# A change to a kernel

A Trainium2 kernel in raw Bass. Each change is traced through the code before it is run; then its result is given, and at the end why.

## The inputs

From the reference program:

~~~python
kernel_name = 'mk_vit_tower_postln_d2_tok_img768_r4_195dc9'
~~~

The reference program's inputs, by name, type and shape:

~~~text
x: float32 [8, 3, 128, 128]
L0_tok_w_patch: float32 [768, 192]
L0_tok_b_patch: float32 [192]
L0_tok_g1: float32 [192]
L0_tok_beta1: float32 [192]
L0_tok_w_qkv: float32 [192, 2304]
L0_tok_w_out: float32 [768, 192]
L0_tok_b_out: float32 [192]
L0_tok_g2: float32 [192]
L0_tok_beta2: float32 [192]
L0_tok_w_ff1: float32 [192, 768]
L0_tok_b_ff1: float32 [768]
L0_tok_w_ff2: float32 [768, 192]
L0_tok_b_ff2: float32 [192]
L0_attn_wq: float32 [4, 192, 192]
L0_attn_wk: float32 [4, 192, 192]
L0_attn_wv: float32 [4, 192, 192]
L0_attn_wo: float32 [4, 192, 192]
L0_attn_w_gate: float32 [192, 768]
L0_attn_w_up: float32 [192, 768]
L0_ffn_v_w: float32 [192]
L0_ffn_v_b: float32 []
L0_ffn_gate_w: float32 [192, 8]
L0_ffn_gate_b: float32 [8]
L0_ffn_w1: float32 [8, 192, 768]
L0_ffn_b1: float32 [8, 768]
L0_ffn_w2: float32 [8, 768, 192]
L0_ffn_b2: float32 [8, 192]
L0_ffn_out_w: float32 [2, 192]
L0_ffn_out_b: float32 [192]
L0_ffn_bk_scale: float32 [192]
L1_attn_log_slope: float32 [12]
L1_attn_Wq: float32 [192, 192]
L1_attn_Wk: float32 [192, 192]
L1_attn_Wv: float32 [192, 192]
L1_attn_Wo: float32 [192, 192]
L1_attn_Wg1: float32 [192, 16]
L1_attn_Wg2: float32 [16, 192]
L1_attn_ln_w: float32 [192]
L1_attn_ln_b: float32 [192]
L1_ffn_moe0_W1: float32 [192, 768]
L1_ffn_moe0_b1: float32 [768]
L1_ffn_moe0_W2: float32 [768, 192]
L1_ffn_moe0_b2: float32 [192]
L1_ffn_A1_W: float32 [5, 192, 768]
L1_ffn_A1_b: float32 [5, 768]
L1_ffn_A2_W: float32 [5, 768, 192]
L1_ffn_A2_b: float32 [5, 192]
L1_ffn_G_W: float32 [6, 192, 2]
L1_ffn_mids: int32 [64]
~~~

## The kernel

This version passes the check below. Parts that the changes do not touch are left out, as marked.

~~~python
from contextlib import ExitStack
import numpy as np
import concourse.bass as bass
from concourse import mybir
F32 = mybir.dt.float32
I32 = mybir.dt.int32
F32R = mybir.dt.float32r
ALU = mybir.AluOpType
ACT = mybir.ActivationFunctionType
AX = mybir.AxisListType
P = 128
B, C, IMG, PATCH = 8, 3, 128, 16
GRID = IMG // PATCH
S = GRID * GRID
T = B * S
NT = T // P
D = 192
DB = D - P
CH = ((0, P), (P, DB))
H = 12
PAIRS = H // 2
DH0 = 64
DH = D // H
MLP = 768
NF = MLP // P
EA = 4
EM = 8
NCLS = 6
NC = NCLS * B
EPS = 1e-5
NEG = -1e30
QK = ((0, 0, P, 0), (1, 0, P, P), (0, P, DB, 2 * P), (1, P, DB, 2 * P + DB))
R_FF1, R_MOE, R_M0, R_A1, R_LNA, R_LNB = 0, NF, NF * 9, NF * 10, NF * 15, NF * 15 + 4
NROWS = R_LNB + 4
TURN_OF = {1: 1, 2: 2, 3: 4, 4: 7}
def vit_tower(nc, a, out):
    ctx = ExitStack()
    with ctx:
# ... lines 39 to 42 left out
        def carve(region):
            at = [0]
# ... lines 45 to 54 left out
        ps = ctx.enter_context(nc.psum_tensor("ps", [P, 8, 512], F32))
        ident = sb("ident", [P, P])
        tok = sb("tok", [P, NT, D])
        xn = sb("xn", [P, NT, D])
        xT = sb("xT", [P, 2, T])
# ... lines 60 to 68 left out
        parity = sb("parity", [P, 2])
# ... lines 70 to 82 left out
        wqkv = take(2, 3 * H * DH0)
# ... lines 84 to 103 left out
        kbdB = take(B, 2, S)
        vbd = take(2, NT, PAIRS, 2, 2 * DH + 1)
        qm = take(2, B, 2, S)
# ... lines 107 to 111 left out
        oT1 = take(2, T)
        fT = take(EA, 2, T)
# ... lines 114 to 117 left out
        rawg = takew(2, 2, MLP)
# ... lines 119 to 121 left out
        w2s = takew(NSLOT, NF, D)
        m0w2 = takew(NF, D)
        HALF = 2 * 12 * D
        wguT, wT, woT = [], [], []
        for g in range(2):
            taket = carve(turned[:, g * HALF:(g + 1) * HALF])
            for take_one, n in ((wguT, 2 * 2 * D), (wT, 2 * 3 * D), (woT, 2 * D)):
                for e in range(2):
                    v = taket(n)
                    take_one.append(v.rearrange("p (c n) -> p c n", c=2))
# ... lines 132 to 138 stand in the diff
        w1x = [Split(halves[:, w_at[k]:w_at[k] + 3 * MLP], MLP) for k in (1, 0)]
        xs0 = Split(halves[:, HALF:HALF + 4 * T], T, True)
        wqkx = Split(halves[:, 0:HALF], 2 * H * DH0)
# ... lines 142 to 147 left out
        wqk3 = take(2, 2 * D)
        wvo3 = take(2, 2, D)
        wg1 = take(2, 16)
# ... lines 151 to 153 left out
        a1w = take(5, 2, MLP)
        a2w = take(5, NF, D)
        take = carve(turned[:, xs_at:])
        km3 = take(2, B, 2, S)
        q3 = take(B, 4, S)
        q3b = take(B, 2, S)
# ... lines 160 to 172 left out
        gw = take(2, EM)
        gwc = take(2, NCLS, 2)
        vw = take(2, 1)
# ... lines 176 to 188 left out
        xcls = take(2, NC)
# ... lines 190 to 194 left out
        xg = cmp.rearrange("p a b c -> p (a b c)")[:, 0:4 * NC].rearrange("p (a b c) -> p a b c", a=2, b=2)
        ones = ceq.rearrange("p a b c -> p (a b c)")[:, 0:P]
# ... lines 197 to 209 left out
        names = """wpatch_in rows_in bcast_in wqkv_in wout_in ff_in raw_in rawg_in small_in
# ... lines 211 to 213 left out
            wt_mm wt_act wt_dve
            var_ready rstd_ready ln_done xT_mm xT_act xT_dve
            q0_mm k0_mm v0_mm q0_done k0_done v0_done s0_mm sub0 exp0 p0_done t0_mm pT0_done
            pv0_mm oT0_done zeros_made
            tok_mm tok_done bias_added
            mixer_left h_mm h_act y_mm y_half y_done
            qk1_mm qk1_dve qk1_act v1_mm v1_done s1_mm s1_read sub1 exp1 t1_mm pT1_done pv1_mm o1_done
            ot1_mm ot1_done wo1_mm fT_act fT_dve gu_mm silu_done
            lg_mm lg_sub lg_exp comb_done combT_mm combT_done v_mm chain_in feat_out extra_mm extra_done
            gate1_mm gate1_done gate3_mm gate3_done q3_mm q3_done k3_done v3_mm v3_done km_done
# ... lines 224 to 230 stand in the diff
        w2_in = [sem(f"w2_in{i}") for i in range(NSLOT)]
        def col(i):
            return colc[:, i:i + 1]
        def two(bank):
            return ps[:, bank:bank + 2, 0:2 * D]
        def two_t(bank, i):
            return ps[:, bank + i // 2, (i % 2) * D:(i % 2) * D + D]
# ... lines 238 to 248 left out
        def _(sp):
# ... lines 250 to 307 left out
            sp.wait_ge(s["wt_mm"], EA)
            load(m0w2, a["m0w2"].rearrange("(f p) n -> p f n", p=P), "m0_in")
            for e in range(EM):
# ... lines 311 to 313 left out
                for r0, n, at in ((0, P, slice(0, P)), (P, DB, slice(0, DB)), (P, DB, slice(DB, P))):
                    sp.dma_start(w1s[at, k, min(r0, 1)], a["w1"][e, r0:r0 + n]).then_inc(w1_in[k], 16)
# ... lines 316 to 318 left out
                if e == NSLOT - 1:
                    sp.wait_ge(s["gu_mm"], NT)
                    sp.wait_ge(s["silu_done"], NT)
                    sp.wait_ge(s["ln_done"], 3 * NT)
# ... lines 323 to 327 left out
            for b in range(B):
                sp.wait_ge(s["fin_ready"], b // 2 + 1)
                r = S * (b % 2)
                sp.dma_start(o3[b, NCLS:S, :], xn[r + NCLS:r + S, b // 2, :]).then_inc(s["out_done"], 16)
            sp.wait_ge(s["fin_ready"], NT + 1)
            sp.dma_start(o3[:, 0:NCLS, :].rearrange("b i d -> i b d"), clsx[0:NC, :]).then_inc(s["out_done"], 16)
            sp.wait_ge(s["out_done"], 16 * (B + 1))
        @block.gpsimd
        def _(pool):
            steps = [0]
            def link(ins):
                steps[0] += 1
                ins.then_inc(s["pool_step"], 1)
                pool.wait_ge(s["pool_step"], steps[0])
            told = {}
            def tell(ins, name):
                told[name] = told.get(name, 0) + 1
                ins.then_inc(s[name], 1)
                pool.wait_ge(s[name], told[name])
# ... lines 347 to 349 left out
            tell(pool.memset(rowc[:, :], 0.0), "rows_zero")
# ... lines 351 to 353 left out
            for h in range(2):
                r = slice(64 * h, 64 * h + 64)
# ... lines 356 to 362 left out
            link(pool.memset(alt, -1.0))
# ... lines 364 to 369 stand in the diff
                    ins = pool.memset(qbd[64 * h:64 * h + 64, k, :, 1 - h, :], 0.0)
                    if (k, h) != (1, 1):
                        link(ins)
            tell(ins, "zeros_made")
            lns = [0]
            def rsqrt(g, rows=P, n=2):
                lns[0] += 1
                i = slice(2 * g, 2 * g + n)
                pool.wait_ge(s["var_ready"], lns[0])
                link(pool.tensor_scalar(rstd[0:rows, i], mv[0:rows, i, 1], EPS, None, ALU.add))
                tell(pool.tensor_tensor(rstd[0:rows, i], rstd[0:rows, i], neghalf[0:rows, i], ALU.pow), "rstd_ready")
# ... lines 381 to 383 left out
            def add_bias(name, n):
                pool.wait_ge(s["ln_done"], NT * n)
# ... lines 386 to 389 left out
                tell(ins, "bias_added")
# ... lines 391 to 393 left out
            for c, (r0, n) in enumerate(CH):
                for e in range(EA):
# ... lines 396 to 403 stand in the diff
            for k in range(2):
                for im in range(2):
                    r = slice(64 * im, 64 * im + 64)
# ... lines 407 to 409 left out
            tell(ins, "zeros_made")
            pool.wait_ge(s["decay_exp"], 1)
            for h in range(2):
                r = slice(64 * h, 64 * h + 64)
# ... lines 414 to 417 left out
            tell(ins, "decay_done")
            norm()
# ... lines 420 to 425 stand in the diff
            for k in range(2):
                pool.dma_start(frow[k:k + 1].rearrange("o (b n) -> o b n", n=S), chF[:, k, :]).then_inc(s["chF_in"], 16)
# ... lines 428 to 433 stand in the diff
            for i in range(NT):
                ins = pool.tensor_tensor(xn[:, i, :], xn[:, i, :], bc["ln_b"][:, :], ALU.add)
            tell(ins, "bias_added")
# ... lines 437 to 439 left out
            tell(pool.memset(hmix, 0.0), "zeros_made")
            norm()
            rsqrt(0, NC, 1)
        @block.scalar
        def _(act):
# ... lines 445 to 447 left out
            def weights_high(w, raw_w, second=None):
# ... lines 449 to 451 left out
                act.activation(w.both, raw_w[:, 1, 0:w.high.shape[1]], ACT.Copy).then_inc(s["wx_hi"], 1)
            def tokens_out(n, x, bank, norm=None):
# ... lines 454 to 459 left out
                out_of(xT[:, 0, :], ps[:, bank, :], 0).then_inc(s["xT_act"], 1)
                out_of(x.high, ps[:, bank, :], 0).then_inc(s["xs_hiA"], 1)
                act.wait_ge(s["xT_dve"], n)
                out_of(x.both, ps[:, bank + 1, :], 1).then_inc(s["xs_hi"], 1)
            act.wait_ge(s["wqkv_in"], 16)
            weights_high(wqkx, wqkv, s["wqkvB_in"])
            def turned_weights(e):
# ... lines 467 to 470 left out
                act.activation(wguT[e][:, 0, :], ps[:, 4, 0:2 * D], ACT.Copy).then_inc(s["wt_act"], 1)
            act.wait_ge(s["colc_done"], 1)
            tokens_out(1, xs0, 6, norm=0)
            def exp0(hp):
                act.wait_ge(s["sub0"], hp + 1)
                act.activation(p0[:, hp % 2], p0[:, hp % 2], ACT.Exp, scale=DH0 ** -0.5).then_inc(s["exp0"], 1)
# ... lines 477 to 514 left out
            def hidden(dst, bias0, func, tiles=range(NF)):
                for f in tiles:
                    bank = jobs[0] % 4
                    jobs[0] += 1
                    act.wait_ge(s["h_mm"], jobs[0])
                    act.activation(dst[:, f, :], ps[:, bank, :], func, bias=col(bias0 + f)).then_inc(s["h_act"], 1)
# ... lines 521 to 524 left out
            act.activation(xT[:, 0, :], ps[:, 6, :], ACT.Copy).then_inc(s["xT_act"], 1)
# ... lines 526 to 560 left out
            def w1_high(e):
                act.wait_ge(w1_in[e % NSLOT], 48 * (e // NSLOT + 1))
                if e >= 2:
                    act.wait_ge(s["h_mm"], NF * e)
                act.activation(w1x[e % 2].high, w1s[:, e % NSLOT, 0], ACT.Copy)
                act.activation(w1x[e % 2].both, w1s[:, e % NSLOT, 1], ACT.Copy).then_inc(s["w1_hi"], 1)
# ... lines 567 to 571 left out
            for n in range(N1 + 2):
# ... lines 573 to 582 left out
                if t == 1 and e >= 1:
                    act.wait_ge(s["wo1_mm"], 2 * e - 1)
                    act.activation(fT[:, e - 1, 0, :], ps[:, 2, :], ACT.Copy).then_inc(s["fT_act"], 1)
                if n in (N1 - 3, N1 - 2):
                    act.wait_ge(s["v1_mm"], 2 * EA)
                    w1_high(n - (N1 - 3))
            for i in range(NT):
                act.wait_ge(s["gu_mm"], i + 1)
                act.activation(gsb[:, i, :], ps[:, 3 + i, 0:D], ACT.Silu).then_inc(s["silu_done"], 1)
# ... lines 592 to 601 left out
            act.activation(xT[:, 0, :], ps[:, 0, :], ACT.Copy).then_inc(s["xT_act"], 1)
# ... lines 603 to 636 left out
            act.activation(xT[:, 0, :], ps[:, 6, :], ACT.Copy).then_inc(s["xT_act"], 1)
# ... lines 638 to 647 left out
        def _(dve):
            steps = [0]
            def link(ins):
                steps[0] += 1
                ins.then_inc(s["dve_step"], 1)
                dve.wait_ge(s["dve_step"], steps[0])
# ... lines 654 to 660 left out
            link(dve.tensor_scalar(parity[:, 0:1], parity[:, 1:2], -1.0, 1.0, ALU.mult, ALU.add))
# ... lines 662 to 665 left out
            def weights_low(w, raw_w, n):
# ... lines 667 to 670 left out
                dve.tensor_tensor(w.both[DB:P], raw_w[DB:P, 1, 0:k], w.both[DB:P].bitcast(F32),
                                  ALU.subtract).then_inc(s["wx_lo"], 1)
            def tokens_low(x, n):
                dve.wait_ge(s["xs_hiA"], n)
# ... lines 675 to 681 stand in the diff
            def moments(src, g, rows=P, n=2):
                tiles = range(2 * g, 2 * g + n)
# ... lines 684 to 692 left out
            def centre(src, dst, g, rows=P, n=2, done="ln_done"):
                deviation()
                for i in range(2 * g, 2 * g + n):
                    dve.tensor_scalar(dst(i), src(i), mv[0:rows, i, 0:1], rstd[0:rows, i:i + 1],
                                      ALU.subtract, ALU.mult).then_inc(s[done], 1)
# ... lines 698 to 700 left out
            for j in range(2):
                dve.wait_ge(s["patch_mm"], j + 1)
                ins = dve.tensor_tensor(tok[:, 2 * j:2 * j + 2, :],
                                        ps[:, 6 + j, 0:2 * D].rearrange("p (a b) -> p a b", a=2),
                                        bc["b_patch"][:, :].unsqueeze(1).to_broadcast([P, 2, D]), ALU.add)
# ... lines 706 to 710 left out
            for h in range(2):
                r = slice(64 * h, 64 * h + 64)
# ... lines 713 to 715 left out
                centre(of(tok), of(xn), g)
            def turned_weights(e):
# ... lines 718 to 726 stand in the diff
                dve.wait_ge(s["k0_mm"], hp + 1)
                if hp >= 2:
                    dve.wait_ge(s["s0_mm"], hp - 1)
                dve.tensor_copy(kT0[:, hp % 2, :], ps[:, 1, :]).then_inc(s["k0_done"], 1)
            def softmax0_in(hp):
# ... lines 732 to 735 left out
                sc = ps[:, 3 + k, :].rearrange("p (b j) -> p b j", b=B)
                link(dve.tensor_reduce(mx0[:, 0, :], sc, AX.X, ALU.max))
                dve.tensor_tensor(p0[:, k], sc, mx0[:, 0, :].unsqueeze(2).to_broadcast([P, B, S]),
                                  ALU.subtract).then_inc(s["sub0"], 1)
            def softmax0_out(hp):
# ... lines 741 to 744 left out
                dve.tensor_tensor(p0[:, k], p0[:, k], mx0[:, 1, :].unsqueeze(2).to_broadcast([P, B, S]),
                                  ALU.mult).then_inc(s["p0_done"], 1)
# ... lines 747 to 761 left out
            def residual(bank, g):
                toks[0] += 1
                dve.wait_ge(s["tok_mm"], toks[0])
                dve.tensor_tensor(tok2[:, g], tok2[:, g], ps[:, bank + g, 0:2 * D], ALU.add).then_inc(s["tok_done"], 1)
# ... lines 766 to 768 left out
            for g in range(2):
                residual(6, g)
                moments(of(tok), g)
# ... lines 772 to 778 stand in the diff
            residual(6, 0)
            turned_weights(2)
# ... lines 781 to 783 left out
            dve.tensor_copy(xT[0:DB, 1, :], ps[0:DB, 7, :]).then_inc(s["xT_dve"], 1)
            def q_out(e):
                for c, (r0, n) in enumerate(CH):
                    dve.wait_ge(s["qk1_mm"], 3 * e + 2 * c + 1)
# ... lines 788 to 796 stand in the diff
                dve.wait_ge(s["s1_mm"], n + 1)
                if n >= 2:
                    dve.wait_ge(s["t1_mm"], n - 1)
                pk = p1[:, k].rearrange("p a m j -> p (a m) j")
                for m in range(2):
                    ins = dve.scalar_tensor_tensor(
                        p1[:, k, :, m, :], ps[:, 3 + 2 * k + m, 0:PAIRS * S].rearrange("p (a j) -> p a j", a=PAIRS),
                        DH ** -0.5, causal[:, :].unsqueeze(1).to_broadcast([P, PAIRS, S]), ALU.mult, ALU.add)
# ... lines 805 to 807 left out
                dve.tensor_tensor(pk, pk, mx1[:, k, :].unsqueeze(2).to_broadcast([P, 2 * PAIRS, S]),
# ... lines 809 to 822 left out
            def oT_out(q):
# ... lines 824 to 826 left out
                at = 256 * (q % 2)
# ... lines 828 to 840 left out
            for n in range(N1 + 3):
# ... lines 842 to 847 left out
                elif t == NT - 1 and e < EA - 1:
# ... lines 849 to 853 left out
                elif t == 2 and e >= 1:
                    if e == EA:
# ... lines 856 to 862 stand in the diff
                for i in (2 * g, 2 * g + 1):
                    dve.wait_ge(s["silu_done"], i + 1)
                    ins = dve.tensor_tensor(gsb[:, i, :], gsb[:, i, :], ps[:, 3 + i, D:2 * D], ALU.mult)
# ... lines 866 to 871 left out
            centre(of(tok), of(xn), 0)
# ... lines 873 to 879 stand in the diff
            link(dve.tensor_scalar(vrow, ps[0:1, 4, :], vb[0:1], 3.0, ALU.add, ALU.min))
# ... lines 881 to 883 left out
            dve.wait_ge(s["lg_mm"], 1)
            gb = gateb[:, :].unsqueeze(1).to_broadcast([P, NT, EM])
            link(dve.tensor_tensor(lg, ps[:, 5, 0:NT * EM].rearrange("p (a b) -> p a b", a=NT), gb, ALU.add))
            link(dve.tensor_reduce(lmx, lg, AX.X, ALU.max))
            dve.tensor_tensor(lg, lg, lmx.unsqueeze(2).to_broadcast([P, NT, EM]),
# ... lines 889 to 892 left out
            link(dve.tensor_tensor(pr, lg, lmx.unsqueeze(2).to_broadcast([P, NT, EM]), ALU.mult))
# ... lines 894 to 907 left out
            dve.tensor_tensor(comb, comb, lmx.unsqueeze(2).to_broadcast([P, NT, EM]),
                              ALU.mult).then_inc(s["comb_done"], 1)
# ... lines 910 to 921 left out
            def chains_end():
                dve.tensor_tensor(chS[:, :, 0], chS[:, :, 0], alt, ALU.mult).then_inc(s["chain_in"], 1)
# ... lines 924 to 972 left out
            dve.tensor_copy(xT[0:DB, 1, :], ps[0:DB, 1, :]).then_inc(s["xT_dve"], 1)
# ... lines 974 to 992 left out
            for g in range(2):
                dve.wait_ge(s["pv3_mm"], g + 1)
                og = pairs_of(gate3)[:, g]
                dve.tensor_tensor(og, og, ps[:, 4 + g, 0:2 * D], ALU.mult).then_inc(s["og_done"], 1)
            dve.wait_ge(s["xT_mm"], 6)
            dve.tensor_copy(xT[0:DB, 1, :], ps[0:DB, 7, :]).then_inc(s["xT_dve"], 1)
# ... lines 999 to 1005 left out
            def joined(g):
                deviation()
                for i in (2 * g, 2 * g + 1):
                    ins = dve.scalar_tensor_tensor(tok[:, i, :], tok[:, i, :], rstd[:, i:i + 1], xn[:, i, :],
                                                   ALU.mult, ALU.add)
# ... lines 1011 to 1020 left out
                moments(of(tok), g)
# ... lines 1022 to 1041 stand in the diff
            cl = ps[:, 4, 0:2 * NC].rearrange("p (q n) -> p q n", q=2)
            link(dve.tensor_copy(cls_l, cl))
            link(dve.tensor_tensor(cls_s, cls_l[:, 0, :], cls_l[:, 1, :], ALU.max))
            dve.tensor_tensor(cls_l, cls_l, cls_s.unsqueeze(1).to_broadcast([P, 2, NC]),
# ... lines 1046 to 1049 left out
            link(dve.tensor_tensor(cls_l, cls_l, cls_s.unsqueeze(1).to_broadcast([P, 2, NC]), ALU.mult))
            dve.tensor_tensor(cls_m[:, 0, :], cls_l[:, 0, :], cls_l[:, 1, :], ALU.is_gt)
            link(dve.tensor_tensor(cls_m[:, 1, :], cls_l[:, 1, :], cls_l[:, 0, :], ALU.is_gt))
            for i in range(NCLS):
                n = slice(i * B, (i + 1) * B)
# ... lines 1055 to 1087 left out
        def _(pe):
            def mm(o, l, r, start, stop):
                return pe.matmul(o, l, r, start=start, stop=stop)
            def tr(o, i):
                k = i.shape[0]
                return pe.transpose(o, i, ident[0:k, 0:k])
# ... lines 1094 to 1111 left out
            tr(ps[:, 1, 0:NROWS], rowc[0:NROWS, :]).then_inc(s["colc_mm"], 1)
            def turn_weights(e):
# ... lines 1114 to 1116 left out
                if e >= 1:
                    pe.wait_ge(s["wt_act"], e)
                    pe.wait_ge(s["wt_dve"], e)
                for oc, (o0, on) in enumerate(CH):
                    for m in range(3):
                        for ic, (i0, n) in enumerate(CH):
                            bank, at = ((2 if ic else 0), QK[2 * oc + m][3]) if m < 2 else (1, ic * D + o0)
                            tr(ps[0:n, bank, at:at + on], raw[0:on, oc, e, m, i0:i0 + n])
# ... lines 1125 to 1133 stand in the diff
                    pe.matmul(ps[:, bank, 0:P], ident[:, :], ident[:, :], start=True, stop=True)
            def turn_tokens(x, n, normed=None, bank=6, twice=False, halves=None):
                for i in range(NT):
                    if halves:
                        pe.wait_ge(s[halves], i // 2 + 1)
                    if normed:
                        pe.wait_ge(s["ln_done"], NT * (normed - 1) + i + 1)
                    for c, (r0, rn) in enumerate(CH):
                        ins = tr(ps[0:rn, bank + c, i * P:(i + 1) * P], x[:, i, r0:r0 + rn])
                    if twice:
                        ins = mm(ps[DB:P, bank + 1, i * P:(i + 1) * P], x[:, i, P:D], ident[:, :], True, True)
                ins.then_inc(s["xT_mm"], 1)
            def xT_ready(n):
                pe.wait_ge(s["xT_act"], n)
                pe.wait_ge(s["xT_dve"], n)
# ... lines 1149 to 1154 left out
            def split_product(o, w, n, x, turn=0):
                if turn:
                    pe.wait_ge(s["xs_hi"], turn)
                mm(o, w.high[:, n], x.high, True, False)
                mm(o, w.low[:, n], x.high, False, False)
                mm(o, w.both[:, n], x.both, False, False)
# ... lines 1161 to 1174 stand in the diff
                for m, (made, read) in enumerate((("q0_mm", "q0_done"), ("k0_mm", "k0_done"))):
                    if hp >= 1:
                        pe.wait_ge(s[read], hp)
                    at = m * H * DH0 + hp * P
                    split_product(ps[:, m, :], wqkx, slice(at, at + P), xs0,
                                  turn=int(hp == 0 and m == 0)).then_inc(s[made], 1)
            def scores0(hp):
# ... lines 1182 to 1186 left out
                for b in range(B):
# ... lines 1188 to 1190 left out
            def turn0(hp):
# ... lines 1192 to 1195 left out
                for i in range(NT):
                    ins = tr(ps[:, 5, i * P:(i + 1) * P], p0[:, k, 2 * i:2 * i + 2, :].rearrange("p b j -> p (b j)"))
                ins.then_inc(s["t0_mm"], 1)
            def values0(hp):
# ... lines 1200 to 1204 left out
                for b in range(B):
                    r = slice(64 * (b % 2), 64 * (b % 2) + 64)
                    for h in range(2):
                        ins = mm(ps[64 * h:64 * h + 64, 6 + b % 2, b // 2 * S:(b // 2 + 1) * S],
# ... lines 1209 to 1214 stand in the diff
            scores0(0)
            for hp in range(PAIRS):
# ... lines 1217 to 1237 left out
            pe.wait_ge(s["wt_dve"], 2)
            jobs = [0]
            def up(w, x, tiles=range(NF), turn=0):
                for f in tiles:
                    if jobs[0] >= 4:
                        pe.wait_ge(s["h_act"], jobs[0] - 3)
                    split_product(ps[:, jobs[0] % 4, :], w, slice(f * P, (f + 1) * P), x,
                                  turn if f == 0 else 0).then_inc(s["h_mm"], 1)
                    jobs[0] += 1
# ... lines 1247 to 1256 left out
            up(wffx, xs0, turn=2)
            pe.wait_ge(s["h_act"], jobs[0])
            for i in range(NT):
                for f in range(NF):
                    ins = mm(two_t(6, i), ffh[:, f, i * P:(i + 1) * P], wff2[:, f, :], f == 0, f == NF - 1)
# ... lines 1262 to 1266 left out
            turn_tokens(tok, 3)
            xT_ready(3)
# ... lines 1269 to 1288 stand in the diff
                if t == 0:
                    pe.wait_ge(s["qk1_dve"], 2 * e + 2)
# ... lines 1291 to 1294 left out
                    pe.wait_ge(s["s1_read"], n - 1)
                for m in range(2):
# ... lines 1297 to 1304 stand in the diff
                if n >= 1:
                    pe.wait_ge(s["pT1_done"], n)
                for p in range(PAIRS):
                    ins = tr(ps[:, p // 3, (p % 3) * P:(p % 3 + 1) * P], p1[:, n % 2, p].rearrange("p m j -> p (m j)"))
# ... lines 1309 to 1320 left out
            def turn_o(n):
# ... lines 1322 to 1324 left out
                if n % NT == 0 and n >= NT:
                    pe.wait_ge(s["fT_dve"], n // NT)
                for m in range(2):
                    at = (2 * (n % 2) + m) * P
                    ins = tr(ps[0:96, 2, at:at + P], o1[:, n % 2, m].rearrange("p a d -> p (a d)"))
                ins.then_inc(s["ot1_mm"], 1)
            def join(e, c):
                if c == 0:
                    pe.wait_ge(s["ot1_done"], 2 * e + 2)
# ... lines 1334 to 1349 stand in the diff
            for n in range(N1):
                e, t = divmod(n, NT)
# ... lines 1352 to 1358 left out
                else:
                    if t < NT - 1:
                        scores1(n + 1)
                    elif e < EA - 1:
# ... lines 1363 to 1366 left out
                turn1(n)
                if t == 0 and e >= 1:
# ... lines 1369 to 1375 stand in the diff
            gate_up(0, first)
            values1(N1 - 1)
            turn_o(N1 - 2)
            gate_up(1, first)
            turn_o(N1 - 1)
            gate_up(2, first)
# ... lines 1382 to 1412 stand in the diff
                        ins = tr(ps[0:EM, 6, i * P:(i + 1) * P], comb[:, i, :])
                    ins.then_inc(s["combT_mm"], 1)
                if e == EM - 1:
                    pe.wait_ge(s["chF_in"], 32)
                    pe.wait_ge(s["y_done"], EM - 2)
                    for i in range(NT):
                        mm(two_t(6, i), combT[0:EM, i * P:(i + 1) * P], b2m[0:EM], True, False)
                        ins = mm(two_t(6, i), frow[:, i * P:(i + 1) * P], ow3[0:3], False, True)
                    ins.then_inc(s["extra_mm"], 1)
                if e >= 1:
# ... lines 1423 to 1429 left out
                    pe.wait_ge(s["h_act"], NF * (d + 2))
# ... lines 1431 to 1433 left out
            turn_tokens(xn, 5, 4, bank=0)
            xT_ready(5)
# ... lines 1436 to 1450 stand in the diff
            pe.wait_ge(s["v3_done"], 2)
            def values3(t):
                pe.wait_ge(s["e3_done"], t + 1)
                for m in range(2):
                    for p in range(PAIRS):
                        at = t % 2 * D + p * 2 * DH
                        ins = mm(ps[64 * m:64 * m + 64, 4 + t // 2, at:at + 2 * DH], E3[t // 2][:, t % 2, p, m, :],
                                 vbd3[:, 2 * t + m, p].rearrange("p h d -> p (h d)"), True, True)
                return ins
            for t in range(NT):
                if t >= 2:
                    pe.wait_ge(s["e3_done"], t - 1)
                for m in range(2):
# ... lines 1464 to 1471 stand in the diff
                    for i in range(NT):
                        ins = mm(two_t(6, i), g1T[:, i * P:(i + 1) * P], wg2, True, True)
# ... lines 1474 to 1479 left out
            turn_tokens(gate3, 6, halves="og_done")
# ... lines 1481 to 1487 stand in the diff
            turn_tokens(xn, 7, 5, bank=0, twice=True)
            xT_ready(7)
            def cls(c, n):
# ... lines 1491 to 1502 stand in the diff
            pe.wait_ge(s["wx_lo"], 3)
# ... lines 1504 to 1510 stand in the diff
                class_hidden(x + 1)
                up(wm0x, xs, range(3 + x, 4 + x))
# ... lines 1513 to 1517 left out
            for c, (r0, n) in enumerate(CH):
                ins = tr(ps[0:NC, 2, r0:r0 + n], cls(c, n))
            ins.then_inc(s["clsx_mm"], 1)
            pe.wait_ge(s["hmix_done"], 1)
            for x in range(5):
                for f in range(NF):
# ... lines 1524 to 1557 left out
~~~

## The check

Each version is built for the chip and then run in the instruction-level simulator with its race detector on. The run must end, and the outputs must be finite and agree with the reference within bounds. A version can fail by a data race, a semaphore race, a deadlock, NaN or inf, wrong values, a read of memory that it has not written, or a refusal by the build. The simulator fills memory that was never written with NaN and refuses most reads of bytes that still belong to an earlier tile. The race detector takes semaphore waits and drains, with what follows from them, as order. Queue order serves between TensorE's matmuls and transposes, except in the row-tile case below; on another engine it does not order a compute instruction's write after an earlier compute instruction's read, whatever the distance. It also counts as data races, when nothing orders them, two engines on one PSUM bank and 32-partition quadrant, reads included; two matmuls from different row tiles of one tiling mode into one bank and quadrant; and two Pool instructions in which different Q7 cores both read or both write the same 16 partitions, the cores being counted from each operand's start partition. A wait on an engine's compute instruction covers its earlier compute instructions. Most reads of SBUF or PSUM bytes last written under another tensor's name are refused, padding included.

## Change 1, to the kernel above

~~~diff
--- before.py
+++ after.py
@@ -132,7 +132,7 @@
         class Split:
             def __init__(self, v, n, tokens=False):
                 self.high, self.low, self.both = (v[:, k * n:(k + 1) * n] for k in range(3))
-                self.lowB = v[0:DB, 3 * n:4 * n] if tokens else None
+                self.lowB = v[:, 3 * n:4 * n] if tokens else None
         halves = nc.alloc_sbuf_tensor_at("halves", [P, 9216], F32R, offset=turned_at)
         xs_at, w_at = HALF - D * 4, (4 * 2 * D, HALF + 4 * 2 * D)
         xs = Split(halves[:, xs_at:xs_at + 4 * T], T, True)
@@ -224,7 +224,7 @@
             e3_mm e3_done pv3_mm og_done decay_exp decay_done dist_ready
             xg_done cl_mm cl_sub cl_exp mcls_done hc_mm hc_add hc_done hmix_done cls_mm clsx_mm
             w1_hi w1_lo xs_hiA xs_hi xs_lo wx_hiA wx_hi wx_lo wqkvB_in bpatch_in
-            fin_ready dve_step pool_step """.split()
+            fin_ready pad_made dve_step pool_step """.split()
         s = {n: sem(n) for n in names}
         x_in = [sem(f"x_in{i}") for i in range(C)]
         w1_in = [sem(f"w1_in{i}") for i in range(NSLOT)]
@@ -364,6 +364,10 @@
             link(pool.memset(alt.rearrange("p (n c) -> p n c", c=2)[:, :, 0], 1.0))
             link(pool.memset(frow, 1.0))
             tell(pool.memset(mcls, 0.0), "consts_made")
+            for v in (wqkv[DB:P, 1, 2 * H * DH0:], gw[DB:P, 1, :], vw[DB:P, 1, :], gwc[DB:P, 1, :, :],
+                      wqk3[DB:P, 1, :], wvo3[DB:P, 0, 1, :], wvo3[DB:P, 1, 1, :]):
+                link(pool.memset(v, 0.0))
+            tell(pool.memset(wg1[DB:P, 1, :], 0.0), "pad_made")
             pool.wait_ge(s["patch_mm"], 2)
             for k in range(2):
                 for h in range(2):
@@ -396,8 +400,14 @@
                     ins = pool.tensor_copy(rawo[0:n, c, e].rearrange("p h (a d) -> p h a d", a=PAIRS),
                                            raw[0:n, c, e, 3, :].rearrange("p (a h d) -> p h a d", a=PAIRS, h=2))
             tell(ins, "rawo_done")
+            pool.wait_ge(s["k0_mm"], PAIRS)
+            link(pool.memset(wT[0][DB:P, 1, :], 0.0))
+            tell(pool.memset(wT[1][DB:P, 1, :], 0.0), "pad_made")
             norm()
             add_bias("b_ff2", 2)
+            pool.wait_ge(s["h_mm"], NF)
+            link(pool.memset(wT[2][DB:P, 1, :], 0.0))
+            tell(pool.memset(wT[3][DB:P, 1, :], 0.0), "pad_made")
             link(pool.memset(kbd, 0.0))
             link(pool.memset(kbdB, 0.0))
             link(pool.memset(vbd, 0.0))
@@ -420,6 +430,10 @@
             pool.wait_ge(s["chain_in"], 1)
             pool.dma_start(chA[0:8], vrow.rearrange("o (b n) -> o b n", n=S)).then_inc(s["rowmv_in"], 16)
             pool.dma_start(chA[8:16], vrev.rearrange("o (b n) -> o b n", n=S)).then_inc(s["rowmv_in"], 16)
+            pool.wait_ge(s["gu_mm"], NT)
+            pool.wait_ge(s["silu_done"], NT)
+            pool.wait_ge(s["ln_done"], 3 * NT)
+            tell(pool.memset(a1w[DB:P, :, 1, :], 0.0), "pad_made")
             pool.wait_ge(s["chain_in"], 2)
             pool.dma_start(chE, chS[8:16]).then_inc(s["chE_in"], 16)
             pool.wait_ge(s["feat_out"], 1)
@@ -428,6 +442,7 @@
             pool.wait_ge(s["h_mm"], NF * EM)
             link(pool.memset(q3, 0.0))
             link(pool.memset(q3b, 0.0))
+            link(pool.memset(km3[DB:P, 1], 0.0))
             tell(pool.memset(vbd3, 0.0), "zeros_made")
             norm()
             pool.wait_ge(s["xT_mm"], 5)
@@ -675,7 +690,7 @@
                 dve.wait_ge(s["xT_dve"], TURN_OF[n])
                 dve.tensor_tensor(x.low, xT[:, 0, :], x.high.bitcast(F32), ALU.subtract)
                 dve.wait_ge(s["xs_hi"], n)
-                dve.tensor_tensor(x.lowB, xT[0:DB, 1, :], x.both[0:DB].bitcast(F32),
+                dve.tensor_tensor(x.lowB, xT[:, 1, :], x.both.bitcast(F32),
                                   ALU.subtract).then_inc(s["xs_lo"], 1)
             weights_low(wqkx, wqkv, 1)
             lns = [0]
@@ -718,9 +733,10 @@
                 dve.wait_ge(s["wt_mm"], e + 1)
                 dve.tensor_copy(wT[e][0:DB, 1, 0:2 * D], ps[0:DB, 2, 0:2 * D])
                 dve.tensor_copy(woT[e][0:96, :, :], ps[0:96, 3, 0:2 * D].rearrange("p (a b) -> p a b", a=2))
-                dve.tensor_copy(wguT[e][0:DB, 1, :], ps[0:DB, 5, 0:2 * D]).then_inc(s["wt_dve"], 1)
+                r = slice(DB * (e % 2), DB * (e % 2) + DB)
+                dve.tensor_copy(wguT[e - e % 2][r, 1, :], ps[r, 5, 0:2 * D]).then_inc(s["wt_dve"], 1)
             dve.wait_ge(s["xT_mm"], 1)
-            dve.tensor_scalar(xT[0:DB, 1, :], ps[0:DB, 7, :], col(R_LNB)[0:DB], col(R_LNB + 1)[0:DB],
+            dve.tensor_scalar(xT[:, 1, :], ps[:, 7, :], col(R_LNB), col(R_LNB + 1),
                               ALU.mult, ALU.add).then_inc(s["xT_dve"], 1)
             tokens_low(xs0, 1)
             def k0_out(hp):
@@ -772,7 +788,7 @@
                 centre(of(tok), of(xn), g)
                 turned_weights(g)
             dve.wait_ge(s["xT_mm"], 2)
-            dve.tensor_scalar(xT[0:DB, 1, :], ps[0:DB, 7, :], col(R_LNB + 2)[0:DB], col(R_LNB + 3)[0:DB],
+            dve.tensor_scalar(xT[:, 1, :], ps[:, 7, :], col(R_LNB + 2), col(R_LNB + 3),
                               ALU.mult, ALU.add).then_inc(s["xT_dve"], 1)
             tokens_low(xs0, 2)
             dve.wait_ge(s["bias_added"], 2)
@@ -788,9 +804,9 @@
                     if c == 0 and e >= 1:
                         dve.wait_ge(s["s1_mm"], NT * e)
                     for h in range(2):
-                        ins = dve.tensor_scalar(qm[0:n, c, :, h, :],
-                                                ps[0:n, 3 + 2 * c, :].rearrange("p (b i) -> p b i", b=B),
-                                                parity[0:n, h:h + 1], None, ALU.mult)
+                        ins = dve.tensor_scalar(qm[:, c, :, h, :],
+                                                ps[:, 3 + 2 * c, :].rearrange("p (b i) -> p b i", b=B),
+                                                parity[:, h:h + 1], None, ALU.mult)
                     ins.then_inc(s["qk1_dve"], 1)
             def softmax1_in(n):
                 k = n % 2
@@ -856,7 +872,8 @@
                         w1_low(0)
                         w1_low(1)
                     dve.wait_ge(s["wo1_mm"], 2 * e)
-                    dve.tensor_copy(fT[0:DB, e - 1, 1, :], ps[0:DB, 2, :]).then_inc(s["fT_dve"], 1)
+                    r = slice(DB * ((e - 1) % 2), DB * ((e - 1) % 2) + DB)
+                    dve.tensor_copy(fT[r, (e - 1) // 2 * 2, 1, :], ps[r, 2, :]).then_inc(s["fT_dve"], 1)
                 elif t == 3 and n < N1:
                     oT_out(2 * e)
             def gated(g):
@@ -873,7 +890,7 @@
             moments(of(tok), 1)
             centre(of(tok), of(xn), 1)
             dve.wait_ge(s["xT_mm"], 4)
-            dve.tensor_copy(xT[0:DB, 1, :], ps[0:DB, 1, :]).then_inc(s["xT_dve"], 1)
+            dve.tensor_copy(xT[:, 1, :], ps[:, 1, :]).then_inc(s["xT_dve"], 1)
             tokens_low(xs, 3)
             dve.wait_ge(s["small_in"], 16 * 13)
             dve.wait_ge(s["v_mm"], 1)
@@ -1022,20 +1039,20 @@
             for g in range(2):
                 centre(of(tok), of(xn), g)
             dve.wait_ge(s["xT_mm"], 7)
-            dve.tensor_copy(xT[0:DB, 1, :], ps[0:DB, 1, :]).then_inc(s["xT_dve"], 1)
+            dve.tensor_copy(xT[:, 1, :], ps[:, 1, :]).then_inc(s["xT_dve"], 1)
             dve.wait_ge(s["xT_act"], 7)
             dve.wait_ge(s["xT_dve"], 7)
             for c, (r0, n) in enumerate(CH):
-                ins = dve.tensor_copy(xcls[0:n, c, :].rearrange("p (i b) -> p i b", i=NCLS),
-                                      xT[0:n, c, :].rearrange("p (b n) -> p n b", n=S)[:, 0:NCLS, :])
+                ins = dve.tensor_copy(xcls[:, c, :].rearrange("p (i b) -> p i b", i=NCLS),
+                                      xT[:, c, :].rearrange("p (b n) -> p n b", n=S)[:, 0:NCLS, :])
             ins.then_inc(s["xcls_done"], 1)
             dve.wait_ge(s["xcls_done"], 1)
             dve.memset(ones, 1.0)
             for c, (r0, n) in enumerate(CH):
                 for q in range(2):
-                    ins = dve.tensor_tensor(xg[0:n, c, q, :].rearrange("p (i b) -> p i b", i=NCLS),
-                                            xcls[0:n, c, :].rearrange("p (i b) -> p i b", i=NCLS),
-                                            gwc[0:n, c, :, q:q + 1].to_broadcast([n, NCLS, B]), ALU.mult)
+                    ins = dve.tensor_tensor(xg[:, c, q, :].rearrange("p (i b) -> p i b", i=NCLS),
+                                            xcls[:, c, :].rearrange("p (i b) -> p i b", i=NCLS),
+                                            gwc[:, c, :, q:q + 1].to_broadcast([P, NCLS, B]), ALU.mult)
             ins.then_inc(s["xg_done"], 1)
             tokens_low(xs, 4)
             dve.wait_ge(s["cl_mm"], 1)
@@ -1125,9 +1142,13 @@
                     for h in range(2):
                         tr(ps[0:96, 3, h * D + o0:h * D + o0 + on], rawo[0:on, oc, e, h, :])
                     for m in range(2):
-                        for ic, (i0, n) in enumerate(CH):
-                            ins = tr(ps[0:n, 4 + ic, m * D + o0:m * D + o0 + on],
-                                     rawg[0:on, oc, m, e * D + i0:e * D + i0 + n])
+                        at = m * D + o0
+                        tr(ps[:, 4, at:at + on], rawg[0:on, oc, m, e * D:e * D + P])
+                        tail = rawg[0:on, oc, m, e * D + P:e * D + D]
+                        if e % 2 == 0:
+                            ins = tr(ps[0:DB, 5, at:at + on], tail)
+                        else:
+                            ins = mm(ps[DB:P, 5, at:at + on], tail, ident[0:on, 0:on], True, True)
                 ins.then_inc(s["wt_mm"], 1)
             def keep_busy(n, bank):
                 for _ in range(n):
@@ -1161,14 +1182,14 @@
                 if turn:
                     pe.wait_ge(s["xs_lo"], turn)
                 mm(o, w.high[:, n], x.low, False, False)
-                return mm(o, w.both[0:DB, n], x.lowB, False, True)
+                return mm(o, w.both[:, n], x.lowB, False, True)
             def values_in0(hp):
                 if hp >= 1:
                     pe.wait_ge(s["v0_done"], hp)
                 at = 2 * H * DH0 + hp * P
                 for i in range(NT):
                     for c, (r0, n) in enumerate(CH):
-                        ins = mm(ps[:, 2, i * P:(i + 1) * P], xT[0:n, c, i * P:(i + 1) * P], wqkv[0:n, c, at:at + P],
+                        ins = mm(ps[:, 2, i * P:(i + 1) * P], xT[:, c, i * P:(i + 1) * P], wqkv[:, c, at:at + P],
                                  c == 0, c == 1)
                 ins.then_inc(s["v0_mm"], 1)
             def project0(hp):
@@ -1209,6 +1230,7 @@
                                  v0[r, k, b // 2, 64 * h:64 * h + 64],
                                  pT0[r, k, b // 2, 64 * h:64 * h + 64], True, True)
                 ins.then_inc(s["pv0_mm"], 1)
+            pe.wait_ge(s["pad_made"], 1)
             values_in0(0)
             pe.wait_ge(s["wx_lo"], 1)
             project0(0)
@@ -1269,20 +1291,21 @@
             pe.wait_ge(s["wt_act"], 4)
             pe.wait_ge(s["wt_dve"], 4)
             pe.nop().then_inc(s["mixer_left"], 1)
+            pe.wait_ge(s["pad_made"], 3)
             def project1(e):
                 for x in range(3):
                     if x == 2 and e >= 1:
                         pe.wait_ge(s["s1_read"], NT * e)
                     for k, (k0, kn) in enumerate(CH):
-                        ins = mm(ps[:, 3 + x, :], wT[e][0:kn, k, x * P:(x + 1) * P], xT[0:kn, k, :], k == 0, k == 1)
+                        ins = mm(ps[:, 3 + x, :], wT[e][:, k, x * P:(x + 1) * P], xT[:, k, :], k == 0, k == 1)
                     ins.then_inc(s["qk1_mm"], 1)
             def values_in(e):
                 for j in range(2):
                     for m in range(2):
                         i = 2 * j + m
                         for k, (k0, kn) in enumerate(CH):
-                            ins = mm(ps[:, 5 + j, m * D:m * D + D], xT[0:kn, k, i * P:(i + 1) * P],
-                                     wT[e][0:kn, k, 2 * D:3 * D], k == 0, k == 1)
+                            ins = mm(ps[:, 5 + j, m * D:m * D + D], xT[:, k, i * P:(i + 1) * P],
+                                     wT[e][:, k, 2 * D:3 * D], k == 0, k == 1)
                     ins.then_inc(s["v1_mm"], 1)
             def scores1(n):
                 e, t = divmod(n, NT)
@@ -1297,8 +1320,8 @@
                     b, bank = 2 * t + m, 3 + 2 * (n % 2) + m
                     mm(ps[:, bank, 0:4 * S], qm[:, 0, b].rearrange("p h i -> p (h i)"),
                        kbd[:, b].rearrange("p a j -> p (a j)"), True, True)
-                    ins = mm(ps[:, bank, 4 * S:6 * S], qm[0:DB, 1, b].rearrange("p h i -> p (h i)"),
-                             kbdB[0:DB, b].rearrange("p a j -> p (a j)"), True, True)
+                    ins = mm(ps[:, bank, 4 * S:6 * S], qm[:, 1, b].rearrange("p h i -> p (h i)"),
+                             kbdB[:, b].rearrange("p a j -> p (a j)"), True, True)
                 ins.then_inc(s["s1_mm"], 1)
             def turn1(n):
                 pe.wait_ge(s["exp1"], n + 1)
@@ -1334,16 +1357,15 @@
                 else:
                     pe.wait_ge(s["fT_act"], e + 1)
                 r0, n = CH[c]
+                at = DB * (e % 2) if c else 0
                 for h in range(2):
-                    ins = mm(ps[0:n, 2, :], woT[e][0:96, h, r0:r0 + n], oT1[0:96, h, :], h == 0, h == 1)
+                    ins = mm(ps[at:at + n, 2, :], woT[e][0:96, h, r0:r0 + n], oT1[0:96, h, :], h == 0, h == 1)
                 ins.then_inc(s["wo1_mm"], 1)
             pe.wait_ge(s["zeros_made"], 2)
-            def gate_up(i, experts, chunks=(0, 1)):
-                for e in experts:
-                    for c in chunks:
-                        r0, n = CH[c]
-                        ins = mm(ps[:, 3 + i, 0:2 * D], fT[0:n, e, c, i * P:(i + 1) * P], wguT[e][0:n, c, :],
-                                 e == 0 and c == 0, e == EA - 1 and c == 1)
+            def gate_up(i, chunks):
+                for e, c in chunks:
+                    ins = mm(ps[:, 3 + i, 0:2 * D], fT[:, e, c, i * P:(i + 1) * P], wguT[e][:, c, :],
+                             e == 0 and c == 0, e == EA - 2 and c == 1)
                 return ins
             project1(0)
             N1 = EA * NT
@@ -1369,7 +1391,7 @@
                     turn_o(n - 1)
                 elif t >= 2:
                     turn_o(n - 2)
-            first = range(EA - 1)
+            first = ((0, 0), (1, 0), (2, 0), (0, 1))
             pe.wait_ge(s["fT_act"], EA - 1)
             pe.wait_ge(s["fT_dve"], EA - 1)
             pe.wait_ge(s["s1_read"], N1)
@@ -1382,31 +1404,34 @@
             join(EA - 1, 0)
             gate_up(3, first)
             join(EA - 1, 1)
-            last = (EA - 1,)
             pe.wait_ge(s["fT_act"], EA)
-            gate_up(0, last, (0,))
-            gate_up(1, last, (0,))
+            gate_up(0, ((3, 0),))
+            gate_up(1, ((3, 0),))
             pe.wait_ge(s["fT_dve"], EA)
-            gate_up(0, last, (1,)).then_inc(s["gu_mm"], 1)
-            gate_up(1, last, (1,)).then_inc(s["gu_mm"], 1)
-            gate_up(2, last).then_inc(s["gu_mm"], 1)
-            gate_up(3, last).then_inc(s["gu_mm"], 1)
+            gate_up(0, ((2, 1),)).then_inc(s["gu_mm"], 1)
+            gate_up(1, ((2, 1),)).then_inc(s["gu_mm"], 1)
+            gate_up(2, ((3, 0), (2, 1))).then_inc(s["gu_mm"], 1)
+            gate_up(3, ((3, 0), (2, 1))).then_inc(s["gu_mm"], 1)
             keep_busy(14, 2)
             turn_tokens(xn, 4, 3, bank=0, twice=True)
             xT_ready(4)
-            pe.wait_ge(s["small_in"], 16 * 13)
-            for c, (r0, n) in enumerate(CH):
-                ins = mm(ps[0:1, 4, :], vw[0:n, c, :], xT[0:n, c, :], c == 0, c == 1)
-            ins.then_inc(s["v_mm"], 1)
-            for i in range(NT):
-                for c, (r0, n) in enumerate(CH):
-                    ins = mm(ps[:, 5, i * EM:(i + 1) * EM], xT[0:n, c, i * P:(i + 1) * P], gw[0:n, c, :],
-                             c == 0, c == 1)
-            ins.then_inc(s["lg_mm"], 1)
+            def gates():
+                pe.wait_ge(s["small_in"], 16 * 13)
+                for c in range(2):
+                    ins = mm(ps[0:1, 4, :], vw[:, c, :], xT[:, c, :], c == 0, c == 1)
+                ins.then_inc(s["v_mm"], 1)
+                for i in range(NT):
+                    for c in range(2):
+                        ins = mm(ps[:, 5, i * EM:(i + 1) * EM], xT[:, c, i * P:(i + 1) * P], gw[:, c, :],
+                                 c == 0, c == 1)
+                ins.then_inc(s["lg_mm"], 1)
             for e in range(EM + 1):
                 if e < EM:
                     pe.wait_ge(s["w1_lo"], e + 1)
-                    up(w1x[e % 2], xs, turn=3 if e == 0 else 0)
+                    if e == 0:
+                        up(w1x[0], xs, range(2), turn=3)
+                        gates()
+                    up(w1x[e % 2], xs, range(2 if e == 0 else 0, NF))
                 if e == 1:
                     pe.wait_ge(s["comb_done"], 1)
                     for i in range(NT):
@@ -1436,15 +1461,15 @@
             pe.wait_ge(s["s3_in"], 16 * 15)
             for x in range(3):
                 for k, (k0, kn) in enumerate(CH):
-                    ins = mm(ps[:, x, :], wqk3[0:kn, k, x * P:(x + 1) * P], xT[0:kn, k, :], k == 0, k == 1)
+                    ins = mm(ps[:, x, :], wqk3[:, k, x * P:(x + 1) * P], xT[:, k, :], k == 0, k == 1)
                 ins.then_inc(s["q3_mm"], 1)
             for i in range(NT):
                 for k, (k0, kn) in enumerate(CH):
-                    ins = mm(two_t(4, i), xT[0:kn, k, i * P:(i + 1) * P], wvo3[0:kn, 0, k, :], k == 0, k == 1)
+                    ins = mm(two_t(4, i), xT[:, k, i * P:(i + 1) * P], wvo3[:, 0, k, :], k == 0, k == 1)
                 if i % 2:
                     ins.then_inc(s["v3_mm"], 1)
             for c, (r0, n) in enumerate(CH):
-                ins = mm(ps[0:16, 7, :], wg1[0:n, c, :], xT[0:n, c, :], c == 0, c == 1)
+                ins = mm(ps[0:16, 7, :], wg1[:, c, :], xT[:, c, :], c == 0, c == 1)
             ins.then_inc(s["gate1_mm"], 1)
             pe.wait_ge(s["q3_done"], 2)
             pe.wait_ge(s["km_done"], 2)
@@ -1464,8 +1489,8 @@
                     b, bank = 2 * t + m, 2 * (t % 2) + m
                     mm(ps[:, bank, 0:4 * S], km3[:, 0, b].rearrange("p h i -> p (h i)"),
                        q3[:, b].rearrange("p a i -> p (a i)"), True, True)
-                    ins = mm(ps[:, bank, 4 * S:6 * S], km3[0:DB, 1, b].rearrange("p h i -> p (h i)"),
-                             q3b[0:DB, b].rearrange("p a i -> p (a i)"), True, True)
+                    ins = mm(ps[:, bank, 4 * S:6 * S], km3[:, 1, b].rearrange("p h i -> p (h i)"),
+                             q3b[:, b].rearrange("p a i -> p (a i)"), True, True)
                 ins.then_inc(s["e3_mm"], 1)
                 if t == 0:
                     pe.wait_ge(s["gate1_done"], 1)
@@ -1481,7 +1506,7 @@
             xT_ready(6)
             for i in range(NT):
                 for k, (k0, kn) in enumerate(CH):
-                    ins = mm(two_t(0, i), xT[0:kn, k, i * P:(i + 1) * P], wvo3[0:kn, 1, k, :], k == 0, k == 1)
+                    ins = mm(two_t(0, i), xT[:, k, i * P:(i + 1) * P], wvo3[:, 1, k, :], k == 0, k == 1)
                 if i % 2:
                     ins.then_inc(s["tok_mm"], 1)
             keep_busy(25, 2)
@@ -1491,12 +1516,13 @@
                 return xcls[0:n, c, :]
             pe.wait_ge(s["xcls_done"], 1)
             pe.wait_ge(s["a_in"], 16 * 15)
+            pe.wait_ge(s["pad_made"], 4)
             def class_hidden(x):
                 if x >= 2:
                     pe.wait_ge(s["hc_add"], x - 1)
                 for f in range(NF):
                     for c, (r0, n) in enumerate(CH):
-                        ins = mm(ps[:, 6 + x % 2, f * NC:(f + 1) * NC], a1w[0:n, x, c, f * P:(f + 1) * P], cls(c, n),
+                        ins = mm(ps[:, 6 + x % 2, f * NC:(f + 1) * NC], a1w[:, x, c, f * P:(f + 1) * P], xcls[:, c, :],
                                  c == 0, c == 1)
                 ins.then_inc(s["hc_mm"], 1)
             class_hidden(0)
@@ -1504,7 +1530,7 @@
             up(wm0x, xs, range(2), turn=4)
             pe.wait_ge(s["xg_done"], 1)
             for c, (r0, n) in enumerate(CH):
-                ins = mm(ps[:, 4, 0:2 * NC], ones[0:n], xg[0:n, c].rearrange("p q n -> p (q n)"), c == 0, c == 1)
+                ins = mm(ps[:, 4, 0:2 * NC], ones, xg[:, c].rearrange("p q n -> p (q n)"), c == 0, c == 1)
             ins.then_inc(s["cl_mm"], 1)
             up(wm0x, xs, range(2, 3))
             for x in range(3):
~~~

### Trace

1. Hunks in order.
- `Split.lowB`: 64 to 128 rows. New semaphore `pad_made`.
- Pool memsets of rows 64:128 in `wqkv`, `gw`, `vw`, `gwc`, `wqk3`, `wvo3`, `wg1`, then `wT[0..3]`, `a1w`, `km3`.
- DVE: `x.lowB`, `xT[:, 1, :]`, `qm[:, c]`, `xcls`, `xg` over all rows; `wguT` and `fT` tails packed by expert parity.
- PE: odd experts' gate/up tails into `ps[64:128, 5]`; most contractions go to K=128; `join` writes bank 2 rows 64:128 for odd e; `gate_up` takes (e, c) pairs; `gates()` moves behind two `up` tiles.

2. Does the wider `lowB` product change the sum? Rows 64:128 of `w.both` get `raw_w - w.both`, the low part. Rows 64:128 of `x` repeat the tail when `twice=True`. The product becomes whi·xlo + wlo·xlo, a small correction towards the exact value. The columns are `xs` 3840..5888, between weights 1536..3840 and 6144..8448, so no overlap arises.

3. Are rows 64:128 of `xT` chunk 1 finite? Turns 1, 2, 4 and 7 copy all of bank 7 or 1, and `x.both` already reads all rows of that bank. Turns 3, 5 and 6 refresh rows 0:64 only, leaving finite values above. The weights there are zero, so each added term is 0.

4. `wT` pads. Wqkx spans columns 0..4608 (3·1536), exactly the first half. The pool waits `k0_mm` ≥ 6, after the last `project0` reads it. For the second half it waits `h_mm` ≥ 6, which covers all six tiles of `up(wffx, xs0, turn=2)`, the last readers of `wffx`, where these pads lie. Could that hang? `up` is not seen to need pool work behind this wait; `add_bias("b_ff2", 2)` stands in front of it. PE takes `pad_made` ≥ 3 before `project1(0)`: tells 1, 2, 3 in order.

5. `a1w` pad waits `gu_mm` 4, `silu_done` 4 and `ln_done` 12, the SP queue's own waits before its late loads. PE wants `pad_made` ≥ 4 before `class_hidden`. The count is four tells in all. Whether `wqk3` and `wvo3` share bytes with an earlier buffer lies in lines left out.

6. Expert packing. e=1 puts its tail in `wguT[0][64:128, 1]` and `fT[64:128, 0, 1]`; e=3 in `wguT[2]` and `fT[.., 2, 1]`. Then (0,1) sums experts 0 and 1, and (2,1) sums 2 and 3. `start` is at (0,0), `stop` at (2,1). `first` reads `fT[:, 0, 1]` after `fT_dve` ≥ 3; (2,1) follows `fT_dve` ≥ 4. This comes out complete.

7. The odd transpose `mm(ps[DB:P, 5, ...], tail, ident[0:on, 0:on], True, True)` gives tail.T, a [64, on] block, with nothing accumulating in bank 5. Contractions start at partition 0, so no second row tile of the same mode appears. Bank 5 is read here by DVE; `wt_act` comes from bank 4.

8. `join` for e=1, c=1 writes bank 2 rows 64:128 after `fT_act` ≥ 2, so ACT has left those quadrants. DVE reads after `wo1_mm` ≥ 4. `turn_o` waits `fT_dve` before it rewrites rows 0:96. Ordered.

9. `q_out(e)`, c=1: DVE waits `qk1_mm` ≥ 3e+3 and now reads `ps[:, 5, :]`, all four quadrants, where it read rows 0:64. What is in rows 64:128? `QK` places q's tail at columns 256..320 and k's tail at 320..384, so x=2 of `project1` leaves k's tail in `ps[64:128, 5]`. The values are harmless if `kbdB` rows 64:128 keep the zeros of `link(pool.memset(kbdB, 0.0))`.

10. Who else reads that half bank? `kbdB[0:DB]` must receive k's tail from it, since the scores contract `qm[0:DB]` with `kbdB[0:DB]`. DVE's printed `q_out` makes only q. The other counter of this step is `qk1_act`, so ScalarE is the likely reader; its lines are left out. With e=0, `qk1_mm` = 3 would release both. Before, DVE held quadrants 0-1 and ACT 2-3 of bank 5, which may overlap. Now both hold 2-3. The Trainium skill's PSUM page says two engines on one bank and quadrant collide, reads against reads included.

11. Is there an order? `q_out` waits `qk1_mm`, and for c=0 `s1_mm`; neither waits `qk1_act`. No ACT line is altered. PE waits `qk1_dve` ≥ 2e+2 separately before scoring, which suggests the ACT side does not already carry that order. An unseen ACT wait on `qk1_dve` would close it; the printed lines show none, and rows 0:64 against 64:128 needed none before.

12. Contrast `tokens_out`: ACT has `act.wait_ge(s["xT_dve"], n)` before reading bank+1, so the widened `xT` reads are safe. For `km3` the change memsets rows 64:128 rather than widening a PSUM read.

13. `gates()` moved: `up(w1x[0], xs, range(2), turn=3)` runs jobs 6 and 7, needing `h_act` ≥ 3 and 4, already met by the earlier `h_act` ≥ 6 wait. DVE finishes `tokens_low(xs, 3)` before waiting `v_mm`, so `xs_lo` arrives. No cycle.

14. `xg`, `xcls`: `gwc` pad rows are zero, while `ones` has all rows. The added terms are 0.

15. Weighing: values, pads and counts hold in the printed lines. The one access not closed is DVE's read of `ps[64:128, 5]` in `q_out` beside ScalarE's read of k's tail. The forecast is a PSUM bank conflict at e=0, with the reservation that the ACT lines are unseen.

Verdict before the run: it fails with a data race (chance of passing: 46 in 100).

### Result

The version failed with a data race.

~~~text
PsumBankConflict: PSUM bank conflict (core 0): Activation READ(ps) and the earlier DVE READ(ps) both use PSUM bank 5, partitions 64-95, and nothing orders them: the earlier instruction is DVE instruction #112 and engine Activation is only synchronized with DVE instructions through #108.
Prior Instruction I-1154 : DVE TensorScalarPtr out=[dt.float32@front_set+7328:[[22960, 128], [128, 8], [1, 64]]] in=[dt.float32@ps_set+2560:[[4096, 128], [1, 512]], dt.float32@parity_set+1:[[2, 128], [1, 1]]] op0=AluOpType.mult reverse0=False op1=AluOpType.bypass reverse1=False apply_transpose=False is_tensor_scalar_addr=False is_scalar_tensor_tensor=False is_tensor_tensor_scan=False negate_second_output=False  update:S[qk1_dve]++1
Current Instruction I-579 : ACT Activation wait:S[qk1_mm]>=3 out=[dt.float32@front_set+2048:[[22960, 32], [128, 8], [1, 64]]] in=[dt.float32@ps_set+264704:[[4096, 32], [1, 512]], 0, 1, 0] func=ActivationFunctionType.Copy 
~~~

## Trying a fix

Steps 9 to 11 found it: DVE #112 is the widened h=1 read of bank 5 in `q_out(0)`; Activation, synchronized through #108, reads partitions 64-95 after `qk1_mm` 3. The repair can return DVE to rows 0:64 yet keep `qm[DB:P, 1]` finite for K=128.

~~~diff
--- before.py
+++ after.py
@@ -804,8 +804,10 @@
                     if c == 0 and e >= 1:
                         dve.wait_ge(s["s1_mm"], NT * e)
+                    if c == 1 and e == 0:
+                        dve.memset(qm[DB:P, 1], 0.0)
                     for h in range(2):
-                        ins = dve.tensor_scalar(qm[:, c, :, h, :],
-                                                ps[:, 3 + 2 * c, :].rearrange("p (b i) -> p b i", b=B),
-                                                parity[:, h:h + 1], None, ALU.mult)
+                        ins = dve.tensor_scalar(qm[0:n, c, :, h, :],
+                                                ps[0:n, 3 + 2 * c, :].rearrange("p (b i) -> p b i", b=B),
+                                                parity[0:n, h:h + 1], None, ALU.mult)
                     ins.then_inc(s["qk1_dve"], 1)
             def softmax1_in(n):
~~~

DVE again reads only partitions 0-63 of bank 5, away from Activation's 64-95. The single memset stands behind `qk1_mm` 3 and before `qk1_dve` 2, which PE awaits before scoring; later experts keep the zeros, so no count changes. `kbdB` rows 64:128 are zero too. The remaining risk is a fault hidden behind this one, above all an early pad memset over bytes shared in left-out lines. A pass is likelier than not. Chance of passing: 80 in 100.

The patched version read memory that it had not written, or went out of bounds.

~~~text
RuntimeError: Attempt to read data for sbuf tensor halves_49 (id: 34) accessed memory that's potentially conflicting with
  - turned (line 40, 
~~~

### A second try, on top of the first

The bank 5 conflict is gone; a second fault that it hid shows. The message is cut: a read of `halves_49` meets bytes that may belong to `turned`; reader and address are missing. The change's `km3[DB:P, 1]` memset fits. `xs_at` is 4608 - 768 = 3840, and each `km3` chunk has 1024 columns, so the memset covers 4864..5888 in rows 64:128: exactly `xs.both` and `xs.lowB`. Pool waits `h_mm` 48. The feed-forward gives the first 6 and each expert 6 more, so 48 ends expert 6; expert 7 still reads `xs` until 54. `q3` and `q3b`, at 5888..8960, only meet `w1x[0]` at 6144..8448, free at 48. The repair can hold the `km3` memset until `h_mm` 54, still ahead of `zeros_made`; the other memsets may keep their wait.

~~~diff
--- before.py
+++ after.py
@@ -443,4 +443,5 @@
             link(pool.memset(q3, 0.0))
             link(pool.memset(q3b, 0.0))
+            pool.wait_ge(s["h_mm"], NF * (EM + 1))
             link(pool.memset(km3[DB:P, 1], 0.0))
             tell(pool.memset(vbd3, 0.0), "zeros_made")
~~~

At `h_mm` 54 all experts' products have read `xs`, so the `km3` zeros cannot reach a live operand, and the later `zeros_made` still publishes them. The new wait delays that tell; a deadlock would need expert 7's products to depend on it, which no printed line shows. The larger risk is another pad memset over shared bytes, or a pad overwritten later, in left-out lines. A pass is favoured, with less margin than the arithmetic alone gives. Chance of passing: 77 in 100.

The patched version passed the check.

The first hunk was run alone: the bank conflict did not come back, and the refused read ended that run. The passing version differs from it only by the new wait. The second hunk was not run alone, and the patched version was not run on a chip. Both faults are cured: DVE leaves the upper half of bank 5, and `km3`'s zeros follow the last expert's reads. The new wait also holds back the `vbd3` memset and its tell, giving up their overlap with that expert. "only meet `w1x[0]`" is false: `q3` also covers 5888..6656 of `xs0`, whose last read was in the feed-forward.

## Why change 1 failed

The deciding rule, one bank and 32-partition quadrant per engine at a time, reads included, comes from the message and from the Trainium skill's PSUM page. That page measured ScalarE-read against VectorE-read on trn2: an error is raised and colliding reads mostly get wrong data. A chip is therefore harmed whenever the two reads overlap, and one semaphore value releases both. Before the change, `ps[0:n, ...]` with n=64 kept DVE in the other two quadrants.

The second fault's rule comes from the check: a write to reused bytes must be ordered after the last read of their old contents, and most reads of bytes last written under another tensor's name are refused. Before the change, this Pool section had no `km3` memset.

The trace in hindsight. Steps 9 to 11 decided the first fault. The ScalarE reader rested on left-out lines; the message confirms it and settles the doubt about an unseen wait on `qk1_dve`.

Step 15 is false in "The one access not closed" and in saying that the pads hold in the printed lines. The `km3[DB:P, 1]` memset was a second fault, with no order against the last expert's reads. The first try's run showed it as a refused read, and the patched version waits for 54. Step 12 mentioned this memset without testing its bytes.

To carry over. When a PSUM read is widened to all partitions, look for another engine that reads or writes the newly covered quadrants of that bank with no wait that orders the two. When a pad memset is added in reused memory, order it after the last use of those exact bytes under their old name.
